# A change to a kernel

A Trainium2 kernel in Tile. Each change is traced through the code before it is run; then its result is given, and at the end why.

## The inputs

The reference program's inputs, by name, type and shape:

~~~text
L0_attn_hidden_states: float32 [8, 256, 128]
L0_attn_Wq: float32 [256, 128]
L0_attn_Wk: float32 [256, 128]
L0_attn_Wv: float32 [1024, 128]
L0_attn_Wo: float32 [128, 1024]
L0_attn_g_weight: float32 [64]
L0_ffn_gate_w: float32 [2, 128]
L0_ffn_w1: float32 [2, 128, 512]
L0_ffn_b1: float32 [2, 512]
L0_ffn_w2: float32 [2, 512, 128]
L0_ffn_b2: float32 [2, 128]
L0_ffn_sw1: float32 [128, 512]
L0_ffn_sb1: float32 [512]
L0_ffn_sw2: float32 [512, 128]
L0_ffn_sb2: float32 [128]
L1_attn_W_qkv: float32 [128, 384]
L1_attn_W_o: float32 [128, 128]
L1_ffn_Wg: float32 [8, 128]
L1_ffn_W1: float32 [8, 256, 128]
L1_ffn_W2: float32 [8, 256, 128]
L1_ffn_W3: float32 [8, 128, 256]
~~~

## The kernel

This version passes the check below. Parts that the changes do not touch are left out, as marked.

~~~python
import math
from contextlib import ExitStack
import numpy as np
import concourse.bass as bass
import concourse.tile as tile
from concourse import mybir
from concourse.masks import make_identity
# ... lines 8 to 13 stand in the diff
P = 128
B, T, D = 8, 256, 128
NT = B * T // P
TG = 4
NG = NT // TG
GW = TG * P
NH = 16
FD = 16
HD = 64
DH = 8
# ... lines 24 to 35 stand in the diff
    theta = np.float32(1.0) / np.float32(10000.0) ** freqs
    ang = np.arange(T, dtype=np.float32)[:, None] * theta[None, :]
    p = np.arange(P)
    c = np.zeros((P, C_END), np.float32)
    c[:, C_COS : C_COS + T] = np.cos(ang)[:, p % half].T
    sign = np.where(p % DH < half, -1.0, 1.0).astype(np.float32)
    c[:, C_SIN : C_SIN + T] = np.sin(ang)[:, p % half].T * sign[:, None]
    for j in range(2):
        c[:, C_M2 + j] = (p // FD) % 2 == j
    for j in range(4):
# ... lines 46 to 59 stand in the diff
    small,
    b2,
    w1,
    w2,
# ... lines 64 to 90 stand in the diff
        t = xpool.tile([P, TG, D], F32, tag="x", name=f"x0_{g}")
        nc.sync.dma_start(
# ... lines 93 to 106 stand in the diff
    b2_sb = load(b2, D, "b2", nc.gpsimd)
# ... lines 108 to 116 stand in the diff
    nc.vector.tensor_copy(ident_bf, ident)
    def blocks(name, inside, outside, lower):
        t = wpool.tile([P, SC], F32, tag="at", name=name)
        nc.gpsimd.memset(t, inside)
        for c in (0, 256):
            nc.gpsimd.affine_select(
                out=t[:, c : c + P],
                in_=t[:, c : c + P],
                compare_op=ALU.is_ge,
                fill=outside,
                base=0,
                pattern=[[-1 if lower else 1, P]],
# ... lines 129 to 143 stand in the diff
        return t
    eps_ln = column("eps_ln", LN_EPS)
    eps_rms = column("eps_rms", RMS_EPS)
    rt_half = column("rt_half", math.sqrt(0.5))
    wo_sb = cpool.tile([P, 8, D], F32, tag="wo", name="wo_sb")
    nc.vector.tensor_scalar_mul(
        wo_sb.rearrange("p c d -> p (c d)"), wo_raw, sml[:, S_G : S_G + 1]
    )
    ones3 = cpool.tile([3, P], F32, tag="ones3", name="ones3")
    nc.gpsimd.memset(ones3, 1.0)
    bsum = cpool.tile([P, D], F32, tag="bsum", name="bsum")
    pb = bank("pb")
    nc.tensor.matmul(pb[:, :D], ones3, b2_sb, start=True, stop=True)
    nc.vector.tensor_copy(bsum, pb[:, :D])
    def transposed(src, name, eng):
        pt = bank(f"pt_{name}")
        for t in range(TG):
            nc.tensor.transpose(pt[:, t * P : (t + 1) * P], src[:, t, :], ident)
        dst = gpool.tile([P, GW], F32, tag="xT", name=f"xT_{name}")
        if eng is nc.scalar:
            nc.scalar.copy(dst, pt)
# ... lines 165 to 171 stand in the diff
            nc.vector.bn_stats(st, r[:, t, :])
            nc.vector.bn_aggr(mv[:, t, :], st)
        sd = spool.tile([P, TG], F32, tag="sd", name=f"sd_{name}")
# ... lines 175 to 181 stand in the diff
                r[:, t, :],
                mv[:, t, 0:1],
                rs[:, t : t + 1],
                ALU.subtract,
                ALU.mult,
# ... lines 187 to 321 stand in the diff
        for t in range(TG):
            nc.tensor.matmul(
                pg[:, 2 * t : 2 * t + 2],
                xT[:, t * P : (t + 1) * P],
                sml[:, S_GW : S_GW + 2],
                start=True,
                stop=True,
            )
        sc = spool.tile([P, TG, 2], F32, tag="sc", name=f"sc_{g}")
# ... lines 331 to 342 stand in the diff
            e = (2, 0, 1)[n]
            h[e] = hpool.tile([P, 4, GW], F32, tag="hid", name=f"h_{g}_{e}")
            for c in range(4):
                k = 4 * e + c
                ph = ps_s.tile([P, GW], F32, tag="s", name=f"ph_{g}_{k}")
                nc.tensor.matmul(
                    ph, w1_sb[:, k * P : (k + 1) * P], src, start=True, stop=True
                )
                bias = sml[:, S_B1 + k : S_B1 + k + 1]
                if c % 2 == 0:
                    nc.scalar.activation(h[e][:, c, :], ph, AF.Relu, bias=bias)
# ... lines 354 to 357 left out
        po = ps_a.tile([P, TG, D], F32, tag="a", name=f"pf_{g}")
# ... lines 359 to 371 left out
    def attention1():
        nmx, mTs, prs, aug, ysb, state, rs = {}, {}, {}, {}, {}, {}, {}
        maxima = [
            lpool.tile([P, 2, P], F32, tag=f"mx{i}", name=f"mx{i}", bufs=1) for i in range(2)
# ... lines 376 to 383 left out
        rows = [slice(32 * i, 32 * i + 32) for i in range(4)]
        def pairs(name):
            return [
                ps_q.tile([P, 2, 512], F32, tag="q", name=f"{name}_{h}") for h in range(2)
            ]
        def inputs(g):
            rot = {}
            qT = lpool.tile([P, GW], F32, tag="rq", name=f"rq_{g}")
            kr = lpool.tile([P, GW], F32, tag="rk", name=f"rk_{g}", bufs=1)
            kT = gpool.tile([P, 4, GW], F32, tag="kT", name=f"kr_{g}")
            state[g] = qT, kT, vaug[g % 2]
            def turn():
                rot["x"] = transposed(xs[g], f"b{g}", nc.scalar)
            def rotated(n, part):
                w, tab = ((wqkv_sb, C_COS), (wsw_sb, C_SIN))[part]
                pq = bank(f"pr_{g}_{n}_{part}")
# ... lines 400 to 402 left out
                t = lpool.tile([P, 2, T], F32, tag="part", name=f"part_{g}_{n}{part}", bufs=3)
# ... lines 404 to 422 left out
            def values():
                pv = bank(f"pw_{g}")
                for t in range(TG):
                    nc.tensor.matmul(
                        pv[:, t * P : (t + 1) * P],
                        rot["x"][:, t * P : (t + 1) * P],
                        wqkv_sb[:, 2 * P : 3 * P],
                        start=True,
                        stop=True,
                    )
                nc.scalar.copy(
                    vaug[g % 2][:, :, :, 0:DH].rearrange("p t h d -> p (t h) d"),
                    pv.rearrange("p (n d) -> p n d", d=DH),
                )
# ... lines 437 to 488 left out
        def weights(b, part):
# ... lines 490 to 507 left out
            pr = hpool.tile([P, 4, 512], F32, tag="hid", name=f"pr_{b}{part}")
            for h in range(2):
# ... lines 510 to 512 left out
                nc.gpsimd.affine_select(
# ... lines 514 to 517 left out
                    base=0,
                    pattern=[[0, 2 * n], [1, P]],
                    channel_multiplier=-1,
# ... lines 521 to 542 left out
        def turned(b, q):
            pt = bank(f"pyt_{b}{q}")
# ... lines 545 to 558 left out
        def ended(b):
            g, s = b // 2, b % 2
            y = aug.pop(b)
            pt = bank(f"pyu_{b}")
            for q in range(2):
                nc.tensor.transpose(pt[:, q * P : (q + 1) * P], y[:, q, :], ident)
            yT = lpool.tile([P, T], F32, tag="y1T", name=f"y1T_{b}")
            nc.scalar.copy(yT, pt[:, :T])
            po = bank(f"pz_{b}")
            for q in range(2):
                nc.tensor.matmul(
                    po[:, q * P : (q + 1) * P],
                    yT[:, q * P : (q + 1) * P],
# ... lines 572 to 575 left out
            if s == 0:
                rs[g] = gpool.tile([P, TG, D], F32, tag="r", name=f"r2_{g}")
            nc.vector.tensor_add(
                rs[g][:, 2 * s : 2 * s + 2, :],
                po[:, : 2 * P].rearrange("p (q d) -> p q d", q=2),
# ... lines 581 to 588 stand in the diff
        def more(n=1):
            for _ in range(n):
                if work:
                    f, *a = work.pop(0)
                    f(*a)
        for b in range(-1, B + 2):
            a_, w_, e_, z_ = b + 1 < B and b + 1 >= 0, 0 <= b < B, 0 <= b - 1 < B, 0 <= b - 2 < B
            if b >= 0 and b % 2 == 0 and b // 2 + 1 < NG:
                work += inputs(b // 2 + 1)
# ... lines 598 to 625 left out
    def gates(g, x3):
        xT = transposed(x3, f"g{g}", nc.vector)
# ... lines 628 to 638 left out
        shape = [P, TG, E, E]
        other = s.unsqueeze(2).broadcast_to(shape)
        own = s.unsqueeze(3).broadcast_to(shape)
        gt = spool.tile(shape, F32, tag="gt", name=f"gt_{g}", bufs=2)
# ... lines 643 to 652 left out
        rank = spool.tile([P, TG, E], F32, tag="rank", name=f"rank_{g}")
        nc.vector.tensor_reduce(rank, gt, AX.X, ALU.add)
        top = spool.tile([P, TG, 1], F32, tag="top", name=f"top_{g}")
        nc.vector.tensor_reduce(top, s, AX.X, ALU.max)
        nc.vector.tensor_sub(s, s, top.broadcast_to([P, TG, E]))
        ex = spool.tile([P, TG, E], F32, tag="ex", name=f"ex_{g}")
        nc.scalar.activation(ex, s, AF.Exp)
        num = spool.tile([P, TG, E], F32, tag="num", name=f"num_{g}")
        nc.vector.scalar_tensor_tensor(num, rank, 2.0, ex, ALU.is_lt, ALU.mult)
        den = spool.tile([P, TG, 1], F32, tag="gden", name=f"gden_{g}")
        nc.vector.tensor_reduce(den, num, AX.X, ALU.add)
        rec = spool.tile([P, TG, 1], F32, tag="grec", name=f"grec_{g}")
# ... lines 665 to 671 stand in the diff
        for e in range(E):
            h = hpool.tile([P, 2, GW], F32, tag="hid", name=f"hh_{g}_{e}")
# ... lines 674 to 682 stand in the diff
                nc.vector.tensor_mul(h[:, c, :], ph[:, 1, :], sl)
            po = bank(f"pu_{g}_{e}")
            for t in range(TG):
                for c in range(2):
                    fc = 2 * e + c
# ... lines 688 to 694 stand in the diff
            for t in range(TG):
                nc.vector.scalar_tensor_tensor(
                    r[:, t, :],
                    po[:, t * P : (t + 1) * P],
                    gate[:, t, e : e + 1],
                    x3[:, t, :] if e == 0 else r[:, t, :],
                    ALU.mult,
                    ALU.add,
                )
        y = layernorm(r, f"o{g}")
# ... lines 705 to 717 stand in the diff
        tc.tile_pool(name="ps_a", bufs=1, space=bass.MemoryType.PSUM) as ps_a,
        tc.tile_pool(name="ps_m", bufs=1, space=bass.MemoryType.PSUM) as ps_m,
        tc.manual_schedule(engines={mybir.EngineType.PE}),
    ):
        attention1()
# ... lines 723 to 732 stand in the diff
    "small",
    "b2",
    "w1",
    "w2",
# ... lines 737 to 744 stand in the diff
def laid_out(i):
    def chunks(w, n):
        return w.reshape(n, P, -1).transpose(1, 0, 2).reshape(P, -1)
    w1 = np.concatenate([i["L0_ffn_w1"], i["L0_ffn_sw1"][None]])
    w2 = np.concatenate([i["L0_ffn_w2"], i["L0_ffn_sw2"][None]])
    b1 = np.concatenate([i["L0_ffn_b1"], i["L0_ffn_sb1"][None]])
    qkv = i["L1_attn_W_qkv"]
# ... lines 752 to 759 stand in the diff
                i["L1_ffn_Wg"].T,
                b1.reshape(12, P).T,
                np.tile(i["L0_attn_g_weight"], 2)[:, None],
            ],
            1,
        ),
        "b2": np.concatenate([i["L0_ffn_b2"], i["L0_ffn_sb2"][None]]),
        "w1": w1.transpose(1, 0, 2).reshape(P, -1),
        "w2": chunks(w2.reshape(12 * P, D), 12),
# ... lines 769 to 776 stand in the diff
def kernel(**inputs):
    import concourse.bacc as bacc
    from concourse.bass_utils import run_bass_kernel_spmd
    given = laid_out({k: np.asarray(v) for k, v in inputs.items()})
    nc = bacc.Bacc("TRN2", target_bir_lowering=False, num_devices=1)
    arrays, args = {}, []
    for name in _ORDER:
        a = np.ascontiguousarray(given[name])
        arrays[f"in_{name}"] = a
        args.append(
            nc.dram_tensor(
# ... lines 788 to 790 left out
    args.append(nc.dram_tensor("out_0", (B * T, D), F32, kind="ExternalOutput").ap())
# ... lines 792 to 795 left out
~~~

## The check

Each version is built for the chip and then run in the instruction-level simulator with its race detector on. The run must end, and the outputs must be finite and agree with the reference within bounds. A version can fail by a data race, a semaphore race, a deadlock, NaN or inf, wrong values, a read of memory that it has not written, or a refusal by the build. The simulator fills memory that was never written with NaN and refuses most reads of bytes that still belong to an earlier tile. Tile gives a tile its slot at its first write; tiles of one tag take their slots in the order in which the code first writes them, while other ready work may be reordered; a deadlock over slots is found when the kernel is built. The race detector takes semaphore waits and drains, with what follows from them, as order. Queue order serves between TensorE's matmuls and transposes, except in the row-tile case below; on another engine it does not order a compute instruction's write after an earlier compute instruction's read, whatever the distance. It also counts as data races, when nothing orders them, two engines on one PSUM bank and 32-partition quadrant, reads included; two matmuls from different row tiles of one tiling mode into one bank and quadrant; and two Pool instructions in which different Q7 cores both read or both write the same 16 partitions, the cores being counted from each operand's start partition. A wait on an engine's compute instruction covers its earlier compute instructions. Most reads of SBUF or PSUM bytes last written under another tensor's name are refused, padding included.

## Change 1, to the kernel above

~~~diff
--- before.py
+++ after.py
@@ -8,6 +8,7 @@
 from concourse._compat import with_exitstack
 F32 = mybir.dt.float32
 BF16 = mybir.dt.bfloat16
+I32 = mybir.dt.int32
 AF = mybir.ActivationFunctionType
 ALU = mybir.AluOpType
 AX = mybir.AxisListType
@@ -24,12 +25,17 @@
 HID = 512
 E, F = 8, 256
 NFC = E * F // P
+SG = NG - 1
+ST = SG * TG
+SN = 2 * ST + E - 1
+SW = D + 2
 SC = 3 * P
 NEG = -1e30
 LN_EPS = 1e-5
 RMS_EPS = 1e-5
+HEADS = [8 * f + 2 * i + j for f in range(2) for j in range(2) for i in range(4)]
 S_GW, S_WG, S_B1, S_G = 0, 2, 10, 22
-C_COS, C_SIN, C_M2, C_M4, C_TRI, C_PICK, C_END = 0, 256, 512, 514, 518, 582, 1094
+C_COS, C_SIN, C_M2, C_M4, C_TRI, C_TWO, C_SEL, C_PICK, C_FULL, C_TILE, C_DEST, C_END = 0, 256, 512, 514, 518, 582, 614, 742, 1254, 1266, 1297, 1321
 def shape_constants():
     half = DH // 2
     freqs = np.arange(half, dtype=np.float32) / np.float32(half)
@@ -46,14 +52,22 @@
         c[:, C_M4 + j] = (p // DH) % 4 == j
     e = np.arange(E)
     c[:, C_TRI : C_TRI + E * E] = (e[None, :] < e[:, None]).reshape(1, -1)
+    for j in range(2):
+        c[j * HD : (j + 1) * HD, C_TWO + j] = 1.0
+        c[p % 32 == j, C_SEL + j * HD : C_SEL + (j + 1) * HD] = 1.0
     for j in range(4):
         c[p % 32 == j, C_PICK + j * P : C_PICK + (j + 1) * P] = 1.0
+    c[:, C_FULL : C_FULL + ST] = P * np.arange(ST)
+    c[:, C_TILE : C_TILE + SN] = np.arange(SN)
+    tr = np.arange(2 * ST)
+    c[:, C_DEST : C_DEST + 2 * ST] = 2 * ((tr // 2)[None, :] * P + p[:, None]) + tr % 2
     return c
 @with_exitstack
 def network(
     ctx: ExitStack,
     tc: tile.TileContext,
     x,
+    xt,
     wqk,
     wv,
     wo,
@@ -64,27 +78,28 @@
     wqkv,
     wsw,
     wo1,
-    e1,
-    e2,
+    e12,
     e3,
     consts,
     out,
 ):
     nc = tc.nc
     early = ExitStack()
+    dram = ctx.enter_context(tc.tile_pool(name="dram", bufs=1, space=bass.MemoryType.DRAM))
     cpool = ctx.enter_context(tc.tile_pool(name="const", bufs=1))
     xpool = ctx.enter_context(tc.tile_pool(name="x", bufs=8))
     gpool = ctx.enter_context(tc.tile_pool(name="group", bufs=2))
     hpool = ctx.enter_context(tc.tile_pool(name="hidden", bufs=4))
-    wpool = ctx.enter_context(tc.tile_pool(name="work", bufs=3))
     spool = ctx.enter_context(tc.tile_pool(name="stat", bufs=4))
-    ps_s = early.enter_context(tc.tile_pool(name="ps_s", bufs=2, space=bass.MemoryType.PSUM))
-    ps_a = early.enter_context(tc.tile_pool(name="ps_a", bufs=1, space=bass.MemoryType.PSUM))
+    layer0 = ExitStack()
+    wpool = layer0.enter_context(tc.tile_pool(name="work", bufs=3))
+    lpool = layer0.enter_context(tc.tile_pool(name="layer0", bufs=2))
+    ps_a = early.enter_context(tc.tile_pool(name="ps_a", bufs=2, space=bass.MemoryType.PSUM))
     ps_m = early.enter_context(tc.tile_pool(name="ps_m", bufs=2, space=bass.MemoryType.PSUM))
     def bank(name):
         return ps_m.tile([P, 512], F32, tag="m", name=name)
-    def load(src, cols, name, eng):
-        t = cpool.tile([src.shape[0], cols], F32, tag=name, name=name)
+    def load(src, cols, name, eng, pool=cpool):
+        t = pool.tile([src.shape[0], cols], F32, tag=name, name=name)
         eng.dma_start(t, src)
         return t
     def load_x(g):
@@ -93,14 +108,20 @@
             t, x[g * GW : (g + 1) * GW, :].rearrange("(t p) d -> p t d", p=P)
         )
         return t
-    xs = {0: load_x(0)}
+    def load_xt(g):
+        t = lpool.tile([P, GW], F32, tag="xt", name=f"xt_{g}", bufs=NG)
+        nc.sync.dma_start(t, xt[:, g * GW : (g + 1) * GW])
+        return t
+    xts = {0: load_xt(0)}
     wqk_sb = load(wqk, 512, "wqk", nc.scalar)
     cst = load(consts, C_END, "cst", nc.gpsimd)
     wv_sb = load(wv, 1024, "wv", nc.scalar)
     sml = load(small, 23, "sml", nc.gpsimd)
     wo_raw = hpool.tile([P, 8 * D], F32, tag="hid", name="wo_raw")
     nc.scalar.dma_start(wo_raw, wo)
+    xs = {0: load_x(0)}
     for g in range(1, NG):
+        xts[g] = load_xt(g)
         xs[g] = load_x(g)
     w1_sb = load(w1, 3 * HID, "w1", nc.sync)
     w2_sb = load(w2, 3 * HID, "w2", nc.sync)
@@ -108,9 +129,6 @@
     wqkv_sb = load(wqkv, 3 * D, "wqkv", nc.gpsimd)
     wsw_sb = load(wsw, 2 * D, "wsw", nc.gpsimd)
     wo1_sb = load(wo1, D, "wo1", nc.gpsimd)
-    e1_sb = load(e1, E * F, "e1", nc.sync)
-    e2_sb = load(e2, E * F, "e2", nc.sync)
-    e3_sb = load(e3, E * F, "e3", nc.sync)
     ident = cpool.tile([P, P], F32, tag="ident", name="ident")
     make_identity(nc, ident)
     ident_bf = cpool.tile([P, P], BF16, tag="ident_bf", name="ident_bf")
@@ -129,15 +147,37 @@
                 channel_multiplier=1 if lower else -1,
             )
         return t
-    causal = cpool.tile([P, 2, SC], F32, tag="causal", name="causal")
+    causal = cpool.tile([P, 2 * P], F32, tag="causal", name="causal")
     c1 = blocks("c1", 1.0, 0.0, False)
     for a in range(2):
-        nc.vector.tensor_copy(causal[:, a, :], c1)
+        nc.vector.tensor_copy(causal[:, a * P : (a + 1) * P], c1[:, 0:P])
     neg = blocks("neg", 0.0, NEG, True)
     mask = cpool.tile([P, 4 * P], BF16, tag="mask", name="mask")
     for j in range(4):
         nc.vector.tensor_copy(mask[:, j * P : (j + 1) * P], neg[:, 0:P])
     pick = cst[:, C_PICK : C_PICK + 4 * P].rearrange("p (j k) -> p j k", j=4)
+    before = cpool.tile([P, P], BF16, tag="before", name="before")
+    nc.gpsimd.memset(before, 1.0)
+    nc.gpsimd.affine_select(
+        out=before,
+        in_=before,
+        compare_op=ALU.is_ge,
+        fill=0.0,
+        base=-1,
+        pattern=[[1, P]],
+        channel_multiplier=-1,
+    )
+    ones_bf = cpool.tile([P, P], BF16, tag="ones_bf", name="ones_bf")
+    nc.gpsimd.memset(ones_bf, 1.0)
+    slots = dram.tile([SN * P, SW], F32, tag="slots", name="slots")
+    answers = dram.tile([2 * ST * P, D], F32, tag="answers", name="answers")
+    empty = cpool.tile([P, SW], F32, tag="empty", name="empty")
+    nc.gpsimd.memset(empty, 0.0)
+    nc.gpsimd.memset(empty[:, D + 1 : D + 2], 1e6)
+    fill = nc.sync.dma_start(
+        slots.rearrange("(t p) w -> p t w", p=P),
+        empty.unsqueeze(1).broadcast_to([P, SN, SW]),
+    )
     def column(name, value):
         t = cpool.tile([P, 1], F32, tag=name, name=name)
         nc.gpsimd.memset(t, value)
@@ -165,7 +205,7 @@
         else:
             nc.vector.tensor_copy(dst, pt)
         return dst
-    def layernorm(r, name):
+    def layernorm(r, name, y=None):
         mv = spool.tile([P, TG, 2], F32, tag="mv", name=f"mv_{name}")
         for t in range(TG):
             st = spool.tile([P, 6], F32, tag="bn", name=f"bn_{name}_{t}")
@@ -175,7 +215,8 @@
         nc.scalar.activation(sd, mv[:, :, 1], AF.Sqrt, bias=eps_ln)
         rs = spool.tile([P, TG], F32, tag="rs", name=f"rs_{name}")
         nc.vector.reciprocal(rs, sd)
-        y = xpool.tile([P, TG, D], F32, tag="x", name=f"x_{name}")
+        if y is None:
+            y = xpool.tile([P, TG, D], F32, tag="x", name=f"x_{name}")
         for t in range(TG):
             nc.vector.tensor_scalar(
                 y[:, t, :],
@@ -187,135 +228,218 @@
             )
         return y
     SQ_SCALE = 0.25 * math.sqrt(0.5)
-    def attention0_inputs(g):
-        xT = transposed(xs[g], f"a{g}", nc.scalar)
-        qT = lpool.tile([P, 2, GW], F32, tag="qT", name=f"qT_{g}")
-        kT = gpool.tile([P, 4, GW], F32, tag="kT", name=f"kT_{g}")
-        for f in range(2):
-            pq = bank(f"pq_{g}_{f}")
-            nc.tensor.matmul(
-                pq, wqk_sb[:, f * P : (f + 1) * P], xT, start=True, stop=True
-            )
-            nc.scalar.copy(qT[:, f, :], pq)
-            pk = bank(f"pk_{g}_{f}")
-            nc.tensor.matmul(
-                pk, wqk_sb[:, (2 + f) * P : (3 + f) * P], xT, start=True, stop=True
-            )
-            for j in range(2):
-                nc.vector.tensor_scalar_mul(
-                    kT[:, 2 * f + j, :], pk, cst[:, C_M2 + j : C_M2 + j + 1]
-                )
-        v = []
-        for t in range(TG):
-            if t % 2 == 0:
-                v.append(hpool.tile([P, 2, NH * HD], F32, tag="hid", name=f"v_{g}_{t}"))
+    def attention0():
+        two = cst[:, C_TWO : C_TWO + 32]
+        sel = cst[:, C_SEL : C_SEL + P]
+        xsum = spool.tile([P, B], F32, tag="xsum", name="xsum", bufs=1)
+        vsum = spool.tile([P, 8, B], F32, tag="vsum", name="vsum", bufs=1)
+        rsT = [
+            lpool.tile([P, 512], F32, tag=f"rsT{i}", name=f"rsT{i}", bufs=1) for i in range(2)
+        ]
+        for t in rsT:
+            nc.gpsimd.memset(t, 0.0)
+        qTs, kTs, vs, ys, y2s, ats, pys, rs0 = {}, {}, {}, {}, {}, {}, {}, {}
+        def project(g):
+            xT = xts[g]
+            qTs[g] = lpool.tile([P, 2, GW], F32, tag="qT", name=f"qT_{g}")
+            kTs[g] = gpool.tile([P, 4, GW], F32, tag="kT", name=f"kT_{g}")
+            vs[g] = [
+                hpool.tile([P, 2, NH * HD], F32, tag="hid", name=f"v_{g}_{s}") for s in range(2)
+            ]
+            def queries(f):
+                pq = bank(f"pq_{g}_{f}")
+                nc.tensor.matmul(
+                    pq, wqk_sb[:, f * P : (f + 1) * P], xT, start=True, stop=True
+                )
+                nc.scalar.copy(qTs[g][:, f, :], pq)
+            def keys(f):
+                pk = bank(f"pk_{g}_{f}")
+                nc.tensor.matmul(
+                    pk, wqk_sb[:, (2 + f) * P : (3 + f) * P], xT, start=True, stop=True
+                )
+                for j in range(2):
+                    nc.vector.tensor_scalar_mul(
+                        kTs[g][:, 2 * f + j, :], pk, cst[:, C_M2 + j : C_M2 + j + 1]
+                    )
+            def values(t, hf):
+                pv = bank(f"pv_{g}_{t}_{hf}")
+                w = slice(hf * 512, (hf + 1) * 512)
+                nc.tensor.matmul(
+                    pv, xT[:, t * P : (t + 1) * P], wv_sb[:, w], start=True, stop=True
+                )
+                nc.scalar.copy(vs[g][t // 2][:, t % 2, w], pv)
+            out = []
             for hf in range(2):
-                pv = bank(f"pv_{g}_{t}_{hf}")
-                nc.tensor.matmul(
-                    pv,
-                    xT[:, t * P : (t + 1) * P],
-                    wv_sb[:, hf * 512 : (hf + 1) * 512],
+                out += [(queries, hf), (keys, hf), (values, 0, hf), (values, 1, hf)]
+            out += [(values, t, hf) for hf in range(2) for t in (2, 3)]
+            return out
+        def sums():
+            for g in range(NG):
+                nc.vector.tensor_reduce(
+                    xsum[:, 2 * g : 2 * g + 2],
+                    xts[g].rearrange("p (s q t) -> p s q t", q=2, t=P)[:, :, 0, :],
+                    AX.X,
+                    ALU.add,
+                )
+            pc = bank("pc")
+            for c in range(8):
+                nc.tensor.matmul(
+                    pc[:, c * B : (c + 1) * B],
+                    wv_sb[:, c * P : (c + 1) * P],
+                    xsum,
                     start=True,
                     stop=True,
                 )
-                nc.scalar.copy(v[-1][:, t % 2, hf * 512 : (hf + 1) * 512], pv)
-        return qT, kT, v
-    def attention0_scores(g, s, f, j, ip, qT, kT):
-        ps = ps_s.tile([P, 2, 512], F32, tag="s", name=f"s_{g}{s}{f}{j}{ip}")
-        c = s * T
-        for a in range(2):
-            r = slice(32 * (2 * ip + a), 32 * (2 * ip + a) + 32)
-            nc.tensor.matmul(
-                ps[:, a, 0:256],
-                kT[r, 2 * f + j, c : c + P],
-                qT[r, f, c : c + T],
-                start=True,
-                stop=True,
-            )
-            nc.tensor.matmul(
-                ps[:, a, 256:384],
-                kT[r, 2 * f + j, c + P : c + T],
-                qT[r, f, c + P : c + T],
-                start=True,
-                stop=True,
-            )
-        sq = lpool.tile([P, 2, SC], F32, tag="sq", name=f"sq_{g}{s}{f}{j}{ip}")
-        nc.scalar.activation(sq, ps[:, :, :SC], AF.Square, bias=rt_half, scale=SQ_SCALE)
-        at = wpool.tile([P, 2, SC], F32, tag="at", name=f"at_{g}{s}{f}{j}{ip}")
-        nc.vector.scalar_tensor_tensor(at, sq, 0.5, causal, ALU.add, ALU.mult)
-        return at
-    def attend(ps, at, a, vals, col, width):
-        o = slice(col, col + width)
-        nc.tensor.matmul(ps[:, 0, o], at[:, a, 0:P], vals(0), start=True, stop=True)
-        nc.tensor.matmul(ps[:, 1, o], at[:, a, P : 2 * P], vals(0), start=True, stop=False)
-        nc.tensor.matmul(ps[:, 1, o], at[:, a, 2 * P : SC], vals(1), start=False, stop=True)
-    def attention0_half(g, s, f, qT, kT, v):
-        py = ps_a.tile([P, 2, 512], F32, tag="a", name=f"py_{g}{s}{f}")
-        steps = [(j, ip) for j in range(2) for ip in range(2)]
-        ahead = attention0_scores(g, s, f, *steps[0], qT, kT)
-        for n, (j, ip) in enumerate(steps):
-            at = ahead
-            if n + 1 < len(steps):
-                ahead = attention0_scores(g, s, f, *steps[n + 1], qT, kT)
-            for a in range(2):
-                hh = 2 * (2 * ip + a) + j
-                h = 8 * f + hh
-                attend(
-                    py,
-                    at,
-                    a,
-                    lambda m, h=h: v[s][:, m, h * HD : (h + 1) * HD],
-                    hh * HD,
-                    HD,
-                )
-        y = lpool.tile([P, 2, 512], F32, tag="y", name=f"y_{g}{s}{f}")
-        nc.scalar.copy(y, py)
-        y2 = lpool.tile([P, 2, 512], F32, tag="y2", name=f"y2_{g}{s}{f}")
-        nc.gpsimd.tensor_mul(y2, y, y)
-        ss = spool.tile([P, 16], F32, tag="ss", name=f"ss_{g}{s}{f}")
-        nc.vector.tensor_reduce(
-            ss, y2.rearrange("p q (h e) -> p (q h) e", e=HD), AX.X, ALU.add
-        )
-        sd = spool.tile([P, 16], F32, tag="sdr", name=f"sdr_{g}{s}{f}")
-        nc.scalar.activation(sd, ss, AF.Sqrt, bias=eps_rms, scale=1.0 / HD)
-        rs = spool.tile([P, 16], F32, tag="rsr", name=f"rsr_{g}{s}{f}")
-        nc.vector.reciprocal(rs, sd)
-        yn = lpool.tile([P, 2, 512], F32, tag="yn", name=f"yn_{g}{s}{f}")
-        nc.vector.tensor_mul(
-            yn.rearrange("p q (h e) -> p (q h) e", e=HD),
-            y.rearrange("p q (h e) -> p (q h) e", e=HD),
-            rs.unsqueeze(2).broadcast_to([P, 16, HD]),
-        )
-        yT = lpool.tile([P, 2, 512], F32, tag="yT", name=f"yT_{g}{s}{f}", bufs=3)
-        for q in range(2):
-            pt = bank(f"pyt_{g}{s}{f}{q}")
-            for c in range(4):
-                nc.tensor.transpose(
-                    pt[:, c * P : (c + 1) * P], yn[:, q, c * P : (c + 1) * P], ident
-                )
-            nc.scalar.copy(yT[:, q, :], pt)
-        return yT
-    def attention0(g):
-        qT, kT, v = attention0_inputs(g)
-        r = gpool.tile([P, TG, D], F32, tag="r", name=f"r0_{g}")
-        for s in range(2):
-            yT = [attention0_half(g, s, f, qT, kT, v) for f in range(2)]
-            po = bank(f"po_{g}{s}")
-            for q in range(2):
-                for c in range(8):
-                    nc.tensor.matmul(
-                        po[:, q * P : (q + 1) * P],
-                        yT[c // 4][:, q, (c % 4) * P : (c % 4 + 1) * P],
-                        wo_sb[:, c, :],
-                        start=(c == 0),
-                        stop=(c == 7),
-                    )
+            nc.vector.tensor_scalar_mul(
+                vsum.rearrange("p c b -> p (c b)"), pc[:, : 8 * B], 0.5
+            )
+        def scores(n):
+            b, f, j = n // 4, n // 2 % 2, n % 2
+            g, c = b // 2, (b % 2) * T
+            qT, kT = qTs[g], kTs[g]
+            ps = ps_q.tile([P, 4, 512], F32, tag="q", name=f"s_{n}")
+            rows = [slice(32 * i, 32 * i + 32) for i in range(4)]
+            for i, r in enumerate(rows):
+                nc.tensor.matmul(
+                    ps[:, i, 0:SC].rearrange("p (a q) -> p a q", q=P)[:, 0::2, :],
+                    kT[r, 2 * f + j, c : c + P],
+                    qT[r, f, c : c + T].rearrange("p (a q) -> p a q", q=P),
+                    start=True,
+                    stop=True,
+                )
+            for i, r in enumerate(rows):
+                nc.tensor.matmul(
+                    ps[:, i, P : 2 * P],
+                    kT[r, 2 * f + j, c + P : c + T],
+                    qT[r, f, c + P : c + T],
+                    start=True,
+                    stop=True,
+                )
+            at = wpool.tile([P, 4, SC], F32, tag="at", name=f"at_{n}")
+            nc.scalar.activation(at, ps[:, :, 0:SC], AF.Square, bias=rt_half, scale=SQ_SCALE)
+            nc.vector.scalar_tensor_tensor(
+                at[:, :, 0 : 2 * P],
+                at[:, :, 0 : 2 * P],
+                0.5,
+                causal.unsqueeze(1).broadcast_to([P, 4, 2 * P]),
+                ALU.add,
+                ALU.mult,
+            )
+            ats[n] = at
+        def attend0(n):
+            b, s = n // 4, n % 4
+            at, v = ats.pop(n), vs[b // 2][b % 2]
+            py = ps_a.tile([P, 2, 2, P], F32, tag="a", name=f"py_{n}")
+            for cc in range(2):
+                for part in range(2):
+                    for hh in range(2):
+                        i = 2 * cc + hh
+                        o = slice(HD * hh, HD * hh + HD)
+                        w = slice((4 * s + i) * HD, (4 * s + i + 1) * HD)
+                        if part == 0:
+                            nc.tensor.matmul(
+                                py[o, cc],
+                                v[:, 0, w],
+                                at[:, i, :].rearrange("p (a q) -> p a q", q=P)[:, 0::2, :],
+                                start=True,
+                                stop=False,
+                            )
+                        else:
+                            nc.tensor.matmul(
+                                py[o, cc, 1],
+                                v[:, 1, w],
+                                at[:, i, P : 2 * P],
+                                start=False,
+                                stop=True,
+                            )
+            y = lpool.tile([P, 2, 2, P], F32, tag="y", name=f"y_{n}", bufs=9)
+            nc.scalar.copy(y[:, :, 0, :], py[:, :, 0, :])
             nc.vector.tensor_add(
-                r[:, 2 * s : 2 * s + 2, :],
-                po[:, : 2 * P].rearrange("p (q d) -> p q d", q=2),
-                xs[g][:, 2 * s : 2 * s + 2, :],
-            )
-        return layernorm(r, f"a{g}")
+                y[:, :, 1, :],
+                py[:, :, 1, :],
+                vsum[:, 2 * s : 2 * s + 2, b : b + 1].broadcast_to([P, 2, P]),
+            )
+            y2 = lpool.tile([P, 512], F32, tag="y2", name=f"y2_{n}", bufs=4)
+            yf = y.rearrange("p c q t -> p (c q t)")
+            nc.gpsimd.tensor_mul(y2, yf, yf)
+            ys[n], y2s[n] = yf, y2
+        def norms(b):
+            pm = bank(f"pss_{b}")
+            for s in range(4):
+                nc.tensor.matmul(
+                    pm[32 * s : 32 * s + 32, :], two, y2s.pop(4 * b + s), start=True, stop=True
+                )
+            st = lpool.tile([P, 512], F32, tag="st", name=f"st_{b}", bufs=1)
+            nc.vector.transpose(st, pm)
+            sd = spool.tile([P, 16, 2], F32, tag="sdr", name=f"sdr_{b}")
+            nc.scalar.activation(
+                sd,
+                st.rearrange("p (k r) -> p k r", r=32)[:, :, 0:2],
+                AF.Sqrt,
+                bias=eps_rms,
+                scale=1.0 / HD,
+            )
+            rt = rsT[b % 2]
+            nc.vector.reciprocal(rt.rearrange("p (k r) -> p k r", r=32)[:, :, 0:2], sd)
+            rs = lpool.tile([P, 512], F32, tag="rs", name=f"rs_{b}", bufs=1)
+            nc.vector.transpose(rs, rt)
+            rs0[b] = rs
+        def scaled(b, s):
+            pb = bank(f"pbc_{b}{s}")
+            r = slice(32 * s, 32 * s + 32)
+            nc.tensor.matmul(pb, sel[r, :], rs0[b][r, :], start=True, stop=True)
+            yn = ys.pop(4 * b + s)
+            nc.vector.tensor_mul(yn, yn, pb)
+            ys[b, s] = yn.rearrange("p (c t) -> p c t", c=2)
+        def outputs(b, q):
+            g, t = b // 2, 2 * (b % 2) + q
+            if q == 0:
+                pys[b] = bank(f"po_{b}")
+            po = pys[b][:, q * P : (q + 1) * P]
+            for c in range(8):
+                nc.tensor.matmul(
+                    po,
+                    ys[b, c // 2][:, c % 2, q * P : (q + 1) * P],
+                    wo_sb[:, c, :],
+                    start=(c == 0),
+                    stop=(c == 7),
+                )
+            if t == 0:
+                rs0["r", g] = gpool.tile([P, TG, D], F32, tag="r", name=f"r0_{g}")
+            r = rs0["r", g]
+            nc.vector.tensor_add(r[:, t, :], po, xs[g][:, t, :])
+            if t == TG - 1:
+                xs[g] = layernorm(r, f"a{g}")
+        n_steps = 4 * B
+        work = project(0)
+        for f, *a in work[:4]:
+            f(*a)
+        sums()
+        work = work[4:]
+        for n in range(n_steps + 8):
+            if n < n_steps:
+                if n % 8 == 2 and n // 8 + 1 < NG:
+                    work += project(n // 8 + 1)
+                scores(n)
+            if 1 <= n <= n_steps:
+                attend0(n - 1)
+            for _ in range(2):
+                if work:
+                    f, *a = work.pop(0)
+                    f(*a)
+            b, k = (n - 5) // 4, (n - 5) % 4
+            if 0 <= b < B:
+                if k == 0:
+                    norms(b)
+                if k == 1:
+                    scaled(b, 0)
+                    scaled(b, 1)
+                if k == 2:
+                    scaled(b, 2)
+                    scaled(b, 3)
+                    outputs(b, 0)
+                if k == 3:
+                    outputs(b, 1)
     def ffn0(g, x1):
         xT = transposed(x1, f"f{g}", nc.vector)
         pg = bank(f"pg_{g}")
@@ -331,12 +455,12 @@
         nc.vector.tensor_copy(sc.rearrange("p t e -> p (t e)"), pg[:, : 2 * TG])
         first = spool.tile([P, TG, 1], F32, tag="first", name=f"first_{g}")
         nc.vector.tensor_tensor(first, sc[:, :, 0:1], sc[:, :, 1:2], ALU.is_ge)
-        xm = gpool.tile([P, TG, D], F32, tag="xm", name=f"xm_{g}", bufs=1)
+        xm = midpool.tile([P, TG, D], F32, tag="xm", name=f"xm_{g}", bufs=1)
         nc.vector.tensor_mul(xm, x1, first.broadcast_to([P, TG, D]))
         x0T = transposed(xm, f"m{g}", nc.scalar)
-        x1T = gpool.tile([P, GW], F32, tag="x1T", name=f"x1T_{g}", bufs=1)
+        x1T = midpool.tile([P, GW], F32, tag="x1T", name=f"x1T_{g}", bufs=1)
         nc.gpsimd.tensor_sub(x1T, xT, x0T)
-        res = gpool.tile([P, TG, D], F32, tag="res", name=f"res_{g}")
+        res = midpool.tile([P, TG, D], F32, tag="res", name=f"res_{g}")
         nc.gpsimd.tensor_add(res, x1, bsum.unsqueeze(1).broadcast_to([P, TG, D]))
         h = [None] * 3
         for n, src in enumerate((xT, x0T, x1T)):
@@ -581,8 +705,18 @@
                 xs[g][:, 2 * s : 2 * s + 2, :],
             )
             if s == 1:
-                xs[g] = layernorm(rs[g], f"b{g}")
+                if g < SG:
+                    pays[g] = [
+                        route.tile([P, TG, SW], F32, tag=f"pay{g}{r}", name=f"pay{g}{r}")
+                        for r in range(2)
+                    ]
+                    xs[g] = layernorm(rs[g], f"b{g}", pays[g][0][:, :, 0:D])
+                    nc.scalar.copy(pays[g][1][:, :, 0:D], xs[g])
+                else:
+                    xs[g] = layernorm(rs[g], f"b{g}")
                 gate[g] = gates(g, xs[g])
+                if g == SG - 1:
+                    gate["nets"] = routed(chosen, ranked, pays)
         for f, *a in inputs(0):
             f(*a)
         work = []
@@ -665,7 +799,228 @@
         nc.vector.reciprocal(rec, den)
         gate = cpool.tile([P, TG, E], F32, tag=f"gate{g}", name=f"gate_{g}")
         nc.vector.tensor_mul(gate, num, rec.broadcast_to([P, TG, E]))
+        if g < SG:
+            ts = slice(g * TG, (g + 1) * TG)
+            nc.vector.tensor_single_scalar(chosen[:, ts, :], rank, 2.0, op=ALU.is_lt)
+            for n in range(2):
+                nc.vector.tensor_single_scalar(
+                    ranked[:, ts, n, :], rank, float(n), op=ALU.is_equal
+                )
+            w = spool.tile([P, TG, 2, E], F32, tag="gw", name=f"gw_{g}")
+            nc.vector.tensor_mul(
+                w, ranked[:, ts], gate.unsqueeze(2).broadcast_to([P, TG, 2, E])
+            )
+            for n in range(2):
+                meta = pays[g][n]
+                nc.vector.tensor_reduce(meta[:, :, D : D + 1], w[:, :, n, :], AX.X, ALU.add)
+                nc.vector.tensor_copy(
+                    meta[:, :, D + 1],
+                    cst[:, C_DEST + 2 * g * TG + n : C_DEST + 2 * (g + 1) * TG : 2],
+                )
         return gate
+    def routed(chosen, ranked, pays):
+        n = ST
+        pc = bank("pc1")
+        pcv = pc[:, : E * (n + 1)].rearrange("p (t e) -> p t e", e=E)
+        nc.tensor.matmul(
+            pc[:, : E * (n + 1)],
+            before,
+            chosen.rearrange("p t e -> p (t e)"),
+            start=True,
+            stop=False,
+        )
+        for t in range(n):
+            nc.tensor.matmul(
+                pcv[:, t + 1 :, :],
+                ones_bf,
+                chosen[:, t : t + 1, :].broadcast_to([P, n - t, E]),
+                start=False,
+                stop=(t == n - 1),
+            )
+        cnt = spool.tile([P, n + 1, E], F32, tag="cnt", name="cnt", bufs=1)
+        nc.vector.tensor_copy(cnt, pcv)
+        q = spool.tile([P, E, n], F32, tag="cq", name="cq", bufs=1)
+        nc.vector.tensor_tensor(
+            q,
+            cnt[:, n, :].unsqueeze(2).broadcast_to([P, E, n]),
+            cst[:, C_FULL : C_FULL + n].unsqueeze(1).broadcast_to([P, E, n]),
+            ALU.is_gt,
+        )
+        tiles = spool.tile([P, E], F32, tag="tiles", name="tiles", bufs=1)
+        nc.vector.tensor_reduce(tiles, q, AX.X, ALU.add)
+        w = spool.tile([P, E, E], F32, tag="cw", name="cw", bufs=1)
+        nc.vector.tensor_tensor(
+            w,
+            tiles.unsqueeze(1).broadcast_to([P, E, E]),
+            cst[:, C_TRI : C_TRI + E * E].rearrange("p (a b) -> p a b", a=E),
+            ALU.mult,
+        )
+        base = spool.tile([P, E], F32, tag="base", name="base", bufs=1)
+        nc.vector.tensor_reduce(base, w, AX.X, ALU.add)
+        place = spool.tile([P, n, E], F32, tag="place", name="place", bufs=1)
+        nc.vector.scalar_tensor_tensor(
+            place,
+            base.unsqueeze(1).broadcast_to([P, n, E]),
+            float(P),
+            cnt[:, 0:n, :],
+            ALU.mult,
+            ALU.add,
+        )
+        pick2 = spool.tile([P, n, 2, E], F32, tag="pick2", name="pick2", bufs=1)
+        nc.vector.tensor_tensor(
+            pick2, ranked, place.unsqueeze(2).broadcast_to([P, n, 2, E]), ALU.mult
+        )
+        slot = spool.tile([P, n, 2], F32, tag="slot", name="slot", bufs=1)
+        nc.vector.tensor_reduce(slot, pick2, AX.X, ALU.add)
+        slot_i = spool.tile([P, n, 2], I32, tag="slot_i", name="slot_i", bufs=1)
+        nc.vector.tensor_copy(slot_i, slot)
+        nc.vector.tensor_add(base, base, tiles)
+        u = spool.tile([P, SN, E], F32, tag="cu", name="cu", bufs=1)
+        nc.vector.tensor_tensor(
+            u,
+            base.unsqueeze(1).broadcast_to([P, SN, E]),
+            cst[:, C_TILE : C_TILE + SN].unsqueeze(2).broadcast_to([P, SN, E]),
+            ALU.is_le,
+        )
+        nets = spool.tile([P, SN], F32, tag="nets", name="nets", bufs=1)
+        nc.vector.tensor_reduce(nets, u, AX.X, ALU.add)
+        nets_i = spool.tile([P, SN], I32, tag="nets_i", name="nets_i", bufs=1)
+        nc.vector.tensor_scalar_min(nets_i, nets, float(E - 1))
+        scatters = []
+        for t in range(n):
+            for r in range(2):
+                i = nc.gpsimd.indirect_dma_start(
+                    out=slots,
+                    out_offset=bass.IndirectOffsetOnAxis(ap=slot_i[:, t, r : r + 1], axis=0),
+                    in_=pays[t // TG][r][:, t % TG, :],
+                    in_offset=None,
+                )
+                apart(i, "slots")
+        return nets_i
+    def apart(i, group):
+        tc.declare_no_dep(i.ins, group=group, reason="each row is written once")
+        tc.add_to_no_dep_group(group, i.ins)
+    def networks(nets_i):
+        xg, xT, h, hT, di = {}, {}, {}, {}, {}
+        n_chunks = -(-SN // TG)
+        n_pairs = -(-SN // 2)
+        net = {}
+        def fetch(c):
+            k = min(TG, SN - c * TG)
+            xg[c] = lpool.tile([P, TG, SW], F32, tag="xg", name=f"xg_{c}", bufs=4)
+            nc.sync.dma_start(
+                xg[c][:, :k, :],
+                slots[c * GW : c * GW + k * P, :].rearrange("(t p) w -> p t w", p=P),
+            )
+            di[c] = spool.tile([P, TG], I32, tag="di", name=f"di_{c}")
+            nc.gpsimd.tensor_copy(di[c][:, :k], xg[c][:, :k, D + 1])
+        def turn_in(c):
+            k = min(TG, SN - c * TG)
+            pt = bank(f"px_{c}")
+            for t in range(k):
+                nc.tensor.transpose(pt[:, t * P : (t + 1) * P], xg[c][:, t, 0:D], ident)
+            xT[c] = gpool.tile([P, GW], F32, tag="xT", name=f"xTs_{c}")
+            nc.vector.tensor_copy(xT[c][:, : k * P], pt[:, : k * P])
+        def up(m):
+            ph = ps_s.tile([P, 2, 512], F32, tag="s", name=f"pg_{m}")
+            k = min(2, SN - 2 * m)
+            for a in range(k):
+                i = 2 * m + a
+                net[i] = nc.values_load(
+                    nets_i[0:1, i : i + 1],
+                    engines=[mybir.EngineType.PE],
+                    min_val=0,
+                    max_val=E - 1,
+                    skip_runtime_bounds_check_because="a count of at most 8, and no more than 7",
+                )
+                nc.tensor.matmul(
+                    ph[:, a, :],
+                    xT[i // TG][:, (i % TG) * P : (i % TG + 1) * P],
+                    e12_sb[:, bass.ds(net[i], 1), :].rearrange("p e f -> p (e f)"),
+                    start=True,
+                    stop=True,
+                )
+            sl = lpool.tile([P, 2, F], F32, tag="sl", name=f"sg_{m}")
+            nc.scalar.activation(sl[:, :k], ph[:, :k, 0:F], AF.Silu)
+            h[m] = lpool.tile([P, 2, F], F32, tag="hg", name=f"hg_{m}")
+            nc.vector.tensor_mul(h[m][:, :k], ph[:, :k, F : 2 * F], sl[:, :k])
+        def turn(m):
+            k = min(2, SN - 2 * m)
+            pt = bank(f"ph_{m}")
+            for a in range(k):
+                for c in range(2):
+                    w = slice((2 * a + c) * P, (2 * a + c + 1) * P)
+                    nc.tensor.transpose(pt[:, w], h[m][:, a, c * P : (c + 1) * P], ident)
+            hT[m] = lpool.tile([P, 4, P], F32, tag="hT", name=f"hT_{m}")
+            nc.scalar.copy(
+                hT[m][:, : 2 * k].rearrange("p a q -> p (a q)"), pt[:, : 2 * k * P]
+            )
+        def down(m):
+            k = min(2, SN - 2 * m)
+            po = bank(f"pd_{m}")
+            yg = lpool.tile([P, 2, D], F32, tag="yg", name=f"yg_{m}", bufs=4)
+            for a in range(k):
+                i = 2 * m + a
+                for c in range(2):
+                    nc.tensor.matmul(
+                        po[:, a * P : (a + 1) * P],
+                        hT[m][:, 2 * a + c, :],
+                        e3_sb[:, bass.ds(net[i], 1), c * D : (c + 1) * D].rearrange(
+                            "p e d -> p (e d)"
+                        ),
+                        start=(c == 0),
+                        stop=(c == 1),
+                    )
+            for a in range(k):
+                i = 2 * m + a
+                c, t = i // TG, i % TG
+                gt = xg[c][:, t, D : D + 1]
+                if a == 0:
+                    nc.vector.tensor_scalar_mul(yg[:, a, :], po[:, a * P : (a + 1) * P], gt)
+                else:
+                    nc.scalar.activation(
+                        yg[:, a, :], po[:, a * P : (a + 1) * P], AF.Copy, scale=gt
+                    )
+                j = nc.gpsimd.indirect_dma_start(
+                    out=answers,
+                    out_offset=bass.IndirectOffsetOnAxis(ap=di[c][:, t : t + 1], axis=0),
+                    in_=yg[:, a, :],
+                    in_offset=None,
+                    bounds_check=2 * ST * P - 1,
+                    oob_is_err=False,
+                )
+                apart(j, "answers")
+        for c in range(min(3, n_chunks)):
+            fetch(c)
+        turn_in(0)
+        for m in range(n_pairs + 2):
+            if m < n_pairs:
+                up(m)
+            if m % 2 == 0:
+                c = m // 2
+                if c + 3 < n_chunks:
+                    fetch(c + 3)
+                if c + 1 < n_chunks:
+                    turn_in(c + 1)
+            if 0 <= m - 1 < n_pairs:
+                turn(m - 1)
+            if m - 2 >= 0:
+                down(m - 2)
+    def joined(g, x3):
+        yb = lpool.tile([P, TG, 2, D], F32, tag="yb", name=f"yb_{g}")
+        nc.sync.dma_start(
+            yb,
+            answers[2 * g * GW : 2 * (g + 1) * GW, :].rearrange(
+                "(t p r) d -> p t r d", t=TG, r=2
+            ),
+        )
+        r = gpool.tile([P, TG, D], F32, tag="r", name=f"r3_{g}")
+        nc.gpsimd.tensor_add(r, x3, yb[:, :, 0, :])
+        nc.vector.tensor_add(r, r, yb[:, :, 1, :])
+        y = layernorm(r, f"o{g}")
+        nc.sync.dma_start(
+            out[g * GW : (g + 1) * GW, :].rearrange("(t p) d -> p t d", p=P), y
+        )
     def ffn1(g, x3, gate):
         xT = transposed(x3, f"h{g}", nc.vector)
         r = gpool.tile([P, TG, D], F32, tag="r", name=f"r3_{g}")
@@ -674,9 +1029,10 @@
             for c in range(2):
                 fc = 2 * e + c
                 ph = ps_s.tile([P, 2, 512], F32, tag="s", name=f"pp_{g}_{fc}")
-                for n, w in enumerate((e1_sb, e2_sb)):
+                for n in range(2):
+                    w = n * F + c * P
                     nc.tensor.matmul(
-                        ph[:, n, :], w[:, fc * P : (fc + 1) * P], xT, start=True, stop=True
+                        ph[:, n, :], e12_sb[:, e, w : w + P], xT, start=True, stop=True
                     )
                 sl = lpool.tile([P, GW], F32, tag="sl", name=f"sl_{g}_{fc}")
                 nc.scalar.activation(sl, ph[:, 0, :], AF.Silu)
@@ -688,7 +1044,7 @@
                     nc.tensor.matmul(
                         po[:, t * P : (t + 1) * P],
                         h[:, c, t * P : (t + 1) * P],
-                        e3_sb[:, fc * P : (fc + 1) * P],
+                        e3_sb[:, e, c * D : (c + 1) * D],
                         start=(c == 0),
                         stop=(c == 1),
                     )
@@ -705,13 +1061,24 @@
         nc.sync.dma_start(
             out[g * GW : (g + 1) * GW, :].rearrange("(t p) d -> p t d", p=P), y
         )
-    with tc.tile_pool(name="layer0", bufs=2) as lpool:
+    with (
+        layer0,
+        tc.tile_pool(name="ps_q", bufs=1, space=bass.MemoryType.PSUM) as ps_q,
+        tc.manual_schedule(engines={mybir.EngineType.PE}),
+    ):
+        attention0()
+    ps_s = early.enter_context(tc.tile_pool(name="ps_s", bufs=2, space=bass.MemoryType.PSUM))
+    with tc.tile_pool(name="mid", bufs=2) as midpool:
         for g in range(NG):
-            xs[g] = attention0(g)
-    for g in range(NG):
-        xs[g] = ffn0(g, xs[g])
+            xs[g] = ffn0(g, xs[g])
     early.close()
-    gate = {}
+    gate, pays = {}, {}
+    route = ctx.enter_context(tc.tile_pool(name="route", bufs=1))
+    e12_sb = load(e12, 2 * E * F, "e12", nc.sync, route).rearrange("p (e f) -> p e f", e=E)
+    e3_sb = load(e3, E * F, "e3", nc.sync, route).rearrange("p (e d) -> p e d", e=E)
+    chosen = route.tile([P, ST + 1, E], BF16, tag="chosen", name="chosen")
+    nc.gpsimd.memset(chosen[:, ST, :], 0.0)
+    ranked = route.tile([P, ST, 2, E], F32, tag="ranked", name="ranked")
     with (
         tc.tile_pool(name="layer1", bufs=2) as lpool,
         tc.tile_pool(name="ps_q", bufs=3, space=bass.MemoryType.PSUM) as ps_q,
@@ -723,10 +1090,15 @@
     lpool = ctx.enter_context(tc.tile_pool(name="layer2", bufs=2))
     ps_s = ctx.enter_context(tc.tile_pool(name="ps_s", bufs=2, space=bass.MemoryType.PSUM))
     ps_m = ctx.enter_context(tc.tile_pool(name="ps_m", bufs=3, space=bass.MemoryType.PSUM))
-    for g in range(NG):
-        ffn1(g, xs[g], gate[g])
+    with tc.manual_schedule(engines={mybir.EngineType.PE}):
+        networks(gate["nets"])
+        for g in range(SG, NG):
+            ffn1(g, xs[g], gate[g])
+    for g in range(SG):
+        joined(g, xs[g])
 _ORDER = [
     "x",
+    "xt",
     "wqk",
     "wv",
     "wo",
@@ -737,8 +1109,7 @@
     "wqkv",
     "wsw",
     "wo1",
-    "e1",
-    "e2",
+    "e12",
     "e3",
     "consts",
 ]
@@ -752,8 +1123,9 @@
     return {
         "x": i["L0_attn_hidden_states"].reshape(B * T, D),
         "wqk": np.concatenate([i["L0_attn_Wq"].T, i["L0_attn_Wk"].T], 1),
-        "wv": i["L0_attn_Wv"].T,
-        "wo": chunks(i["L0_attn_Wo"].T, 8),
+        "xt": i["L0_attn_hidden_states"].reshape(B * T, D).T,
+        "wv": i["L0_attn_Wv"].reshape(NH, HD, D)[HEADS].reshape(NH * HD, D).T,
+        "wo": chunks(i["L0_attn_Wo"].T.reshape(NH, HD, D)[HEADS].reshape(NH * HD, D), 8),
         "small": np.concatenate(
             [
                 i["L0_ffn_gate_w"].T,
@@ -769,8 +1141,7 @@
         "wqkv": qkv,
         "wsw": qkv[:, : 2 * D].reshape(D, 2 * NH, 2, DH // 2)[:, :, ::-1].reshape(D, 2 * D),
         "wo1": i["L1_attn_W_o"].reshape(4, 4, DH, D).transpose(1, 0, 2, 3).reshape(D, D),
-        "e1": i["L1_ffn_W1"].reshape(E * F, D).T,
-        "e2": i["L1_ffn_W2"].reshape(E * F, D).T,
+        "e12": np.concatenate([i["L1_ffn_W1"], i["L1_ffn_W2"]], 1).reshape(2 * E * F, D).T,
         "e3": chunks(i["L1_ffn_W3"].transpose(0, 2, 1).reshape(E * F, D), NFC),
         "consts": shape_constants(),
     }
~~~

### Trace

1. Hunks in order.
- `I32`, `SN`=31, `SW`=130, `HEADS`, new constant columns.
- Arguments `xt`, `e12`. DRAM pool; `wpool`/`lpool` close after layer 0; `ps_a` bufs 2.
- `causal` becomes [P,256]; `before`, `ones_bf`, `empty`; DRAM `slots`, `answers`; `fill`.
- `layernorm` takes a destination.
- `attention0` rewritten: `ps_q` (4 banks), tags `y`(9), `y2`(4), `at`(3), `hid`(4).
- `xm`, `x1T`, `res` move to `midpool`.
- `pays`, `chosen`, `ranked`, `routed`, `networks`, `joined`: indirect scatters, register-indexed weights.
- `ffn1` and host layouts re-indexed.

2. Constants: 518+64=582, +32=614, +128=742, +512=1254, +12=1266, +31=1297, +24=1321. Every offset agrees with `C_END`.

3. PSUM. Layer 0: `ps_a` 2×1, `ps_m` 2, `ps_q` 4 = 8 banks. `ffn0`: 2+2+2. Layer 1: 6+1+1. Last phase: 4+3. SBUF in layer 0: const about 36 KiB, x 16, group 24, hidden 32, stat about 13, work 18, layer0 50, about 189 KiB against about 208. Layer 1's own pool lines are left out; `route` adds about 14 KiB beyond the moved weights while `work`, `xm`, `x1T`, `res` leave.

4. `scores`: do row tiles collide? Row tile i writes only `ps[:, i, ...]`, its own bank, on every n. The second `start=True` (columns 128:256) clears bits, not data, as the Trainium skill's "PSUM — Partial Sum Buffer" states, so columns 0:128 and 256:384 survive. Layout: keys0×q0, keys1×q1, keys0×q1. The two diagonal blocks get `+0.5` and `causal`. The third gets neither, and `vsum` = 0.5·Σv over key tile 0 is added to `y[:, :, 1, :]`. `xsum[:, 2g+s]` sums q=0 tokens of sequence 2g+s, and chunk c=2s+cc matches columns (4s+2cc+hh)·64. The missing term is restored exactly.

5. Heads: step n%4=2f+j, row i selects head 8f+2i+j, at position 8f+4j+i in `HEADS`; `wv` and `wo` carry that permutation.

6. `attend0`: `py` is one bank. cc=0: hh=0 starts quadrants 0–1, hh=1 starts quadrants 2–3, then part 1 adds onto set bits. cc=1 starts only after cc=0 has stopped, so no open group loses its bits. ScalarE and VectorE both read `py`; Tile serializes two engines on one bank of one tile. The same covers `po` in `outputs` and `down`.

7. Norms. `pm[32s+j]` holds head j's sum of squares; all 128 partitions are written, rows j≥2 with zeros. The 32×32 transpose puts them at columns 32k+j; the reverse transpose of `rt` reads the other columns, which `nc.gpsimd.memset(t, 0.0)` wrote. `sel` rows 32s+j broadcast to partitions 64j..64j+63. Column tile 96 is among the positions listed in the Trainium skill's "TensorE: Matmul & The Clock Gate". `scaled(b,0)` and `scaled(b,2)` may share a bank from different row tiles, but the slot passes through `tensor_mul(yn, yn, pb)` and its semaphore.

8. Work list. n=0: queries(1), keys(1). n=1: values(0,1),(1,1), first needed by attend0(2) at n=3. n=2,3: tiles 2,3, needed at n=5. `project(1)` runs n=4..9: scores(8) needs n=4's items, scores(10) n=6's, attend0(12) at n=13 needs n=8's. `project(2)` runs 10..15, `project(3)` 18..23. Each producer precedes its consumer. The last `outputs(7,1)` is at n=36 < 40.

9. Slot deadlock? `y`: at n=4b+8 tiles 4b..4b+7 are live, 8 ≤ 9. `y2`: the fifth write, at n=4b+5, precedes `norms(b)` in the code, but it is a GpSimd op and `norms` needs nothing from it, so it only stalls. `hid`: v_0's last read is at n=8, v_2's first write after n=10. `po_b` holds one `m` slot across a step while the work items turn over the other, each freed by its own copy. No cycle forms.

10. Routing. `before[k,m]`=1 for m>k gives earlier tokens in the tile; `ones_bf` adds earlier tiles; row 12 (memset 0) collects totals; 104 columns, one group, one start. `tiles`=ceil(count/128). With 3072 assignments over 8 experts the sum is at most 24+7=31=`SN`, so slot ≤ 3967, inside `slots`. Slots are unique provided ranks are distinct; the tie-break lines are left out. `nets` counts experts ending at or before tile i, clamped to 7. `chosen`, `ranked` and `pays` columns 128 and 129 are written in `gates` for g=0..2 before `routed`.

11. DRAM order. `fill` writes all 3968 rows and belongs to no group, so the first scatter's dependency on it stays. `apart` drops edges only within "slots" and within "answers", whose rows are distinct. `fetch` and `joined` are outside the groups and read after the writers. The Trainium skill's "DMA: Bandwidth & Descriptors" requires unique scatter indices: destinations 2·(tile·128+p)+r cover 0..3071 once each, and empty rows carry 1e6, dropped by `bounds_check=2 * ST * P - 1`, `oob_is_err=False`. `answers` is fully written before "(t p r)" reads it. How the builder and detector treat these groups is not printed.

12. `networks`: 8 chunks, 16 pairs. fetch(c+3) at m=2c is the fifth `xg`; it needs xg[c−1], freed by down(2c−1) at m=2c+1, which does not need chunk c+3. `di` behaves alike. Last chunk k=3, last pair k=1: every read is sliced to k. Empty rows are zeros, so Silu and products stay finite. `e12` per expert is W1 (256) then W2 (256), matching `0:F` and `F:2F`; `e3_sb[:, e, c*D:...]` is chunk 2e+c. GpSimd's compute instructions touch only SBUF, always from partition 0.

13. No fault follows from the printed lines. The riskiest new accesses are the unordered scatters into `slots` and `answers`, closed by unique indices and by `bounds_check`. Next come builder acceptance of `values_load` with register-indexed matmul operands and the layer-1 SBUF total. The version is expected to pass.

Verdict before the run: it passes the check (chance of passing: 64 in 100).

### Result

The version passed the check.

## Why change 1 passed

A near version read memory that it had not written, or went out of bounds:

~~~text
RuntimeError: Attempt to read data for sbuf tensor pay00_2912 (id: 347) accessed memory that's potentially conflicting with
  - xt_1_98 (line 112, id: 13)
~~~

From that version to this one:

~~~diff
--- before.py
+++ after.py
@@ -29,5 +29,5 @@
 ST = SG * TG
 SN = 2 * ST + E - 1
-SW = D + 4
+SW = D + 2
 SC = 3 * P
 NEG = -1e30
~~~

The tightest place is the scatter in `routed`: `in_=pays[t // TG][r][:, t % TG, :]` reads all `SW` columns of a row.

The writers of a `pays` row cover three parts. Columns 0:128 come from `layernorm` into `pays[g][0][:, :, 0:D]` and from `nc.scalar.copy` into `pays[g][1]`. Column 128 comes from `tensor_reduce(meta[:, :, D : D + 1], ...)`. Column 129 comes from `tensor_copy(meta[:, :, D + 1], ...)`. That makes 130 columns, and `SW = D + 2` is 130. Unlike `empty`, `pays` gets no memset.

With `SW = D + 4` the row has 132 columns, and columns 130 and 131 have no writer. The message names `pay00_2912` as the tile read and `xt_1_98` as the conflicting tensor. `xt_1` belongs to the `layer0` pool, which closes before `route` opens, so `pay00` took over its bytes. The message names no instruction; the reader is likely the first scatter, with t=0 and r=0.

The deciding rule is the check's, and the message shows it applied: most reads of bytes last written under another tensor's name are refused, padding included. In the near version, `networks` uses only columns `0:D`, `D` and `D + 1` of `xg`, so those stale bytes would likely not reach the output on a chip (not run).

The trace in hindsight. Step 10 decided it, by finding `pays` columns 128 and 129 written before `routed`. It did not count the written columns against the full-row read of 130, and step 13 placed the main risk elsewhere.

Step 12 is false in "fetch(c+3) at m=2c is the fifth `xg`". At c=0 it is `fetch(3)`, the fourth of four slots; the wait on xg[c−1] begins at c=1.

Step 3 (layer-1 space) and step 10 (tie-break) rested on left-out lines. Step 11 rested on unprinted group handling.

The pass settles that the build accepts `values_load` with register-indexed matmul operands, that SBUF fits, and that the detector accepts the grouped scatters. It settles nothing about the chip.

To carry over. When a tile without a memset is filled column range by column range and then read whole by a DMA, add up the written ranges and compare them with the declared row width. Spare columns keep an earlier tile's bytes, and the check refuses that read.
